# A change to a kernel

A Trainium2 kernel in raw Bass. Each change is traced through the code before it is run; then its result is given, and at the end why.

## The inputs

From the reference program:

~~~python
kernel_name = 'mk_adj_ffn_d4_adj_r2_9c57df'
~~~

The reference program's inputs, by name, type and shape:

~~~text
x: float32 [16, 512, 128]
adj: float32 [512, 512]
L0_gnn_Wg0: float32 [128, 128]
L0_gnn_bg0: float32 [128]
L0_gnn_Wg1: float32 [128, 128]
L0_gnn_bg1: float32 [128]
L0_gnn_Wih: float32 [4, 512, 128]
L0_gnn_Whh: float32 [4, 512, 128]
L0_gnn_bih: float32 [4, 512]
L0_gnn_bhh: float32 [4, 512]
L0_ffn_router_w1: float32 [128, 64]
L0_ffn_router_b1: float32 [64]
L0_ffn_router_w2: float32 [64, 6]
L0_ffn_router_b2: float32 [6]
L0_ffn_expert_w1: float32 [6, 128, 128]
L0_ffn_expert_b1: float32 [6, 128]
L0_ffn_expert_w2: float32 [6, 128, 128]
L0_ffn_expert_b2: float32 [6, 128]
L0_ffn_expert_w3: float32 [6, 128, 128]
L0_ffn_expert_b3: float32 [6, 128]
L1_gnn_W1: float32 [128, 128]
L1_gnn_b1: float32 [128]
L1_gnn_W2: float32 [128, 128]
L1_gnn_b2: float32 [128]
L1_ffn_W_fx: float32 [128, 512]
L1_ffn_b_fx: float32 [512]
L1_ffn_W_x: float32 [128, 512]
L1_ffn_b_x: float32 [512]
L1_ffn_W_slice: float32 [64, 64]
L1_ffn_b_slice: float32 [64]
L1_ffn_W_q: float32 [64, 64]
L1_ffn_W_k: float32 [64, 64]
L1_ffn_W_v: float32 [64, 64]
L1_ffn_W_out: float32 [512, 128]
L1_ffn_b_out: float32 [128]
L1_ffn_temperature: float32 [1, 8, 1, 1]
L2_gnn_W: float32 [128, 128]
L2_gnn_a: float32 [256, 1]
L2_ffn_router_w: float32 [32, 128]
L2_ffn_router_b: float32 [32]
L2_ffn_W1: float32 [32, 128, 32]
L2_ffn_b1: float32 [32, 32]
L2_ffn_W2: float32 [32, 32, 128]
L2_ffn_b2: float32 [32, 128]
L3_gnn_alpha_train: float32 [512]
L3_gnn_w: float32 [128, 128]
L3_gnn_d: float32 [128]
L3_gnn_fc_in_w: float32 [128, 128]
L3_gnn_fc_in_b: float32 [128]
L3_ffn_sW1: float32 [128, 128]
L3_ffn_sb1: float32 [128]
L3_ffn_sW2: float32 [128, 128]
L3_ffn_sb2: float32 [128]
L3_ffn_sW3: float32 [128, 128]
L3_ffn_sb3: float32 [128]
L3_ffn_eW1: float32 [4, 128, 128]
L3_ffn_eb1: float32 [4, 128]
L3_ffn_eW2: float32 [4, 128, 64]
L3_ffn_eb2: float32 [4, 64]
L3_ffn_eW3: float32 [4, 64, 128]
L3_ffn_eb3: float32 [4, 128]
L3_ffn_gW: float32 [128, 4]
L3_ffn_gb: float32 [4]
~~~

## The kernel

This version passes the check below. Parts that the changes do not touch are left out, as marked.

~~~python
from contextlib import ExitStack
import concourse.bass as bass
from concourse import mybir
F32 = mybir.dt.float32
U32 = mybir.dt.uint32
ALU = mybir.AluOpType
ACT = mybir.ActivationFunctionType
AX = mybir.AxisListType
N = 512
B = 16
D = 128
TILES = B * N // 128
class Shared:
    pass
class Common:
# ... lines 16 to 21 left out
    def sb(self, ctx, name, shape, dt=F32):
        return ctx.enter_context(self.nc.sbuf_tensor(name, shape, dt))
    def scope(self, ctx, stage):
        def sb(name, shape, dt=F32):
            return self.sb(ctx, f"{stage}_{name}", shape, dt)
        def sem(name):
            s = ctx.enter_context(self.nc.semaphore(f"{stage}_{name}"))
            self.used.append(s)
            return s
        self.used = []
        return sb, sem
    def block(self, ctx):
        ctx.callback(self.clear, list(self.used))
        return ctx.enter_context(self.nc.Block())
# ... lines 36 to 39 left out
                def _(sp):
                    for s in used:
                        sp.sem_clear(s)
# ... lines 43 to 49 left out
def rsqrt_step(v, y, x, tmp):
    v.tensor_tensor(tmp, y, y, ALU.mult)
    v.drain()
    v.tensor_tensor(tmp, tmp, x, ALU.mult)
    v.drain()
    v.tensor_scalar(tmp, tmp, -0.5, 1.5, ALU.mult, ALU.add)
    v.drain()
    v.tensor_tensor(y, y, tmp, ALU.mult)
    v.drain()
def laplacian_and_tridiagonal(nc, C, adj, adjT, G):
    with ExitStack() as ctx:
        sb, sem = C.scope(ctx, "tri")
# ... lines 62 to 74 left out
        CH = [sb(f"cur_hot{i}", [128, 4, 2]) for i in range(2)]
# ... lines 76 to 83 left out
        red = sb("red", [128, 4, 2])
        row = sb("row", [128, N])
        lrow = sb("lrow", [2 * PANEL, N])
        rrow = sb("rrow", [2 * PANEL, N])
        raw = sb("raw", [128, N, 3])
        alphas = sb("alphas", [128, N])
# ... lines 90 to 96 stand in the diff
            sem(n) for n in ("cur_ready", "tails_ready", "sums_ready", "row_ready"))
        row_copied = sem("row_copied")
        norm_ready = sem("norm_ready")
        chain_ready, scaled, applied, kept, pair_ready, pair_turned = (
            sem(n) for n in ("chain_ready", "scaled", "applied", "kept", "pair_ready", "pair_turned"))
# ... lines 102 to 112 left out
        def before(i):
            return (sum(n for _, n, _ in PANELS[:i]), sum(n * (4 - ph) for ph, n, _ in PANELS[:i]))
        def leaves(i):
            return i in (0, 1, 2, 4)
        def column(m, ph, k):
            return m[:, ph:4, bass.ds(k, 1)].rearrange("p b o -> p (b o)")
        block = C.block(ctx)
        @block.sync
# ... lines 121 to 128 stand in the diff
            pool.memset(C.ones[:, :], 1.0)
            pool.memset(below[:, :, :], 1.0)
            pool.memset(onehot[:, :, :], 0.0)
            pool.memset(ident4[:, :, :], 0.0)
            pool.drain()
            pool.affine_select(out=C.ident[:, :], in_=C.ident[:, :], compare_op=ALU.not_equal, fill=1.0,
                               base=0, pattern=[[-1, 128]], channel_multiplier=1)
            pool.affine_select(out=below[:, :, :], in_=below[:, :, :], compare_op=ALU.is_gt, fill=0.0,
                               base=-1, pattern=[[128, 4], [-1, N]], channel_multiplier=1)
            pool.affine_select(out=onehot[:, :, :], in_=onehot[:, :, :], compare_op=ALU.not_equal, fill=1.0,
                               base=-1, pattern=[[128, 4], [-1, N]], channel_multiplier=1)
            pool.affine_select(out=ident4[:, :, :], in_=ident4[:, :, :], compare_op=ALU.not_equal, fill=1.0,
                               base=0, pattern=[[128, 4], [-1, N]], channel_multiplier=1)
# ... lines 142 to 149 left out
        def _(pe):
# ... lines 151 to 164 left out
            def step(i, ph, q, j):
# ... lines 166 to 169 left out
                def wide(b):
# ... lines 171 to 220 left out
            for i, (ph, count, n) in enumerate(PANELS):
# ... lines 222 to 224 left out
                if leaves(i):
# ... lines 226 to 229 left out
                    pe.wait_ge(panel_copied, done + sum(leaves(h) for h in range(i)) + 1)
# ... lines 231 to 238 left out
        def _(act):
            act.wait_ge(deg_ready, 1)
            act.activation(dinv[:, :], deg[:, :], ACT.Sqrt).then_inc(deg_root, 1)
# ... lines 242 to 244 left out
            def rows_copied(n, c0, c1):
                act.mul(lrow[0:2 * n, c0:c1], P8[0:2 * n, 6, c0:c1], -1.0)
                act.copy(rrow[0:2 * n, c0:c1], P8[0:2 * n, 7, c0:c1]).then_inc(panel_copied, 1)
            def step(i, ph, q, j):
# ... lines 249 to 251 left out
                act.activation(root, n2, ACT.Sqrt, bias=tiny[:, :]).then_inc(norm_ready, 1)
# ... lines 253 to 257 left out
                if j == 0:
                    act.wait_ge(panel_turned, q + (before(i)[0] + sum(leaves(h) for h in range(i)) + 1))
# ... lines 260 to 268 left out
                act.copy(alphas[:, bass.ds(k, 1)], row[:, bass.ds(k + 1, 1)]).then_inc(kept, 1)
                act.wait_ge(pair_ready, k + 1)
                act.copy(ZU[:, own, 2 + 2 * j], Z[:, own, j, 1]).then_inc(pair_turned, 1)
            for i, (ph, count, n) in enumerate(PANELS):
# ... lines 273 to 275 left out
                if leaves(i):
                    act.wait_ge(panel_turned, before(i)[0] + count + sum(leaves(h) for h in range(i)) + 1)
                    rows_copied(n, 128 * ph, 128 * ph + 128)
        @block.vector
        def _(v):
# ... lines 281 to 325 left out
            def step(i, ph, q, j):
# ... lines 327 to 332 left out
                v.wait_ge(norm_ready, k + 1)
# ... lines 334 to 426 left out
UP = 2.0 ** 40
ROUNDS = 44
NB = N // LEAF
def lane_blocks(n):
    out = []
    for g in range(4):
        step = min(n, 128)
        for p in range(0, 128, step):
            out.append((p, p + step, g, (128 * g + p) // n))
    return out
def level_matrices(nc, C, G):
    with ExitStack() as ctx:
        sb, sem = C.scope(ctx, "lvl")
# ... lines 440 to 442 left out
        block = C.block(ctx)
# ... lines 444 to 486 left out
        self.lv, self.n = lv, N >> lv
        self.al = C.sb(ctx, f"al{lv}", [128, self.n, 4])
        self.lo = C.sb(ctx, f"lo{lv}", [128, 4])
        self.width = C.sb(ctx, f"width{lv}", [128, 1])
# ... lines 491 to 495 left out
def bracket_all(nc, C, G, levels, scratch):
    J, CE = SECTIONS, 16
    W = CE * J
    LOW = len(levels) - 1
# ... lines 500 to 504 left out
    for L in levels:
# ... lines 506 to 508 left out
    with ExitStack() as ctx:
        sb, sem = C.scope(ctx, "st")
# ... lines 511 to 530 left out
        kk, kk2, lo, red = (sb(n, [128, LOW, CE]) for n in ("kk", "kk2", "lo", "red"))
        pidx, half = sb("pidx", [128, 5]), sb("half", [128, 1])
        width, bnd = sb("width", [128, LOW]), sb("bnd", [128, LOW])
# ... lines 534 to 538 left out
        add = sb("add", [128, 7, 128], BF)
# ... lines 540 to 548 left out
        for L in levels:
            o, e = level_rows(L.lv)
            m, n, q = e - o, L.n, L.n // CE
            for far in range(2):
                p0 = (64 if L.lv else 0) + 32 * far
# ... lines 554 to 558 left out
        block = C.block(ctx)
        def sums(c):
            return P8[:, c % 3, 0:2 * W]
        def staging(lv):
            at = ring[32 * (lv % 4):32 * (lv % 4) + 1, :, :].rearrange("p t w -> p (t w)")
            return at[:, 4 * N * (lv // 4):4 * N * (lv // 4 + 1)].rearrange("p (r n) -> p r n", r=4)
        def row(t):
            return ring[:, (t - 1) % RING, :] if t else first_row[:, :]
        @block.gpsimd
        def _(pool):
# ... lines 569 to 578 left out
            def eye(at):
                pool.affine_select(out=at, in_=at, compare_op=ALU.not_equal, fill=1.0, base=0, pattern=[[-1, 32]],
                                   channel_multiplier=1)
# ... lines 582 to 599 left out
        def _(sp):
            sp.wait_ge(rows_made, 1)
            for L in levels:
                sp.dma_start(scratch[32 + 4 * L.lv:36 + 4 * L.lv, 0:N].unsqueeze(0),
                             staging(L.lv)).then_inc(staged, 16)
            sp.wait_ge(staged, 16 * len(levels))
            for at, src in loads:
                sp.dma_start(at, src).then_inc(loaded, 16)
            sp.wait_ge(lows_made, 1)
            for L in levels:
                at = lo[64:96, L.lv - 1, :] if L.lv else lo[0:32, 0, :]
                sp.dma_start(scratch[L.lv, 0:N].rearrange("(p c) -> p c", c=CE), at).then_inc(lows_out, 16)
            sp.wait_ge(lows_out, 16 * len(levels))
            for L in levels:
                sp.dma_start(L.lo[:, :], scratch[L.lv, 0:N].rearrange("(g p) -> p g", p=128),
                             allow_slow_non_contiguous=True).then_inc(lows_in, 16)
            sp.wait_ge(lows_in, 16 * len(levels))
        @block.tensor
        def _(pe):
# ... lines 619 to 629 left out
            def run(base, ebase):
                for c in range(PAIRS + 1):
                    if c < PAIRS:
                        if c >= 3:
                            pe.wait_ge(same_made, base + c - 2)
                            pe.nop(nofuse=True)
                        pe.wait_ge(signed, base + c + 1)
# ... lines 637 to 648 left out
                    if c:
                        pe.wait_ge(same_made, base + c)
# ... lines 651 to 672 left out
        def _(act):
            def run(base):
                for c in range(PAIRS + 1):
                    if c < PAIRS:
                        r = 2 * c % RING
                        act.wait_ge(pair_made, base + c + 1)
                        act.activation(sgn[:, c % 8, :, :], ring[:, r:r + 2, :], ACT.Sign).then_inc(signed, 1)
                    if c:
                        act.wait_ge(summed, base + c)
                        act.activation(flat(same[:, (c - 1) % 4, :, :]), sums(c - 1), ACT.Abs).then_inc(same_made, 1)
            run(0)
            with act.Fori(0, FINE) as rd:
                run(rd * PAIRS + PAIRS)
        @block.vector
        def _(v):
# ... lines 688 to 695 left out
            for L in levels:
                lv, n = L.lv, L.n
                p = 32 * (lv % 4)
                to, sq = staging(lv), ab[p:p + 1, :]
# ... lines 700 to 749 left out
            def run(base, ebase):
                near = {}
                p1, p2 = row(0), row(0)
# ... lines 753 to 772 left out
                for t in range(1, HALF + 1):
# ... lines 774 to 776 left out
                    if t % 2 and c >= RING // 2:
                        v.wait_ge(signed, base + c - RING // 2 + 1)
# ... lines 779 to 820 left out
                    if scales:
# ... lines 822 to 826 left out
                        p1, p2 = pair[:, 1, :], pair[:, 0, :]
                    else:
                        p1, p2 = row(t), p1
# ... lines 830 to 843 left out
            def totals(passes):
                v.wait_ge(counted, passes)
                v.tensor_copy(tot[64:128, :, :], counts[64:128, 0:LOW, 0:W])
                v.tensor_reduce(tot[0:64, 0, :], counts[0:64, 0:LOW + 1, 0:W].rearrange("p s w -> p w s"), AX.X, ALU.add)
# ... lines 848 to 850 left out
            def narrow():
                tt(red[:, :, :], red[:, :, :], width[:, :].unsqueeze(2).broadcast_to([128, LOW, CE]), ALU.mult)
                d()
                tt(lo[:, :, :], lo[:, :, :], red[:, :, :], ALU.add)
# ... lines 855 to 858 left out
            for i in range(LOW):
                tt(under[:, :, :], tot[:, i, :].unsqueeze(1).broadcast_to([128, CE, W]),
                   kk2[:, i, :].unsqueeze(2).broadcast_to([128, CE, W]), ALU.is_le)
                d()
                v.tensor_reduce(red[:, i, :], under[:, :, :], AX.X, ALU.add)
                d()
            narrow()
            with v.Fori(0, FINE) as rd:
                ts(width[:, :], width[:, :], 1.0 / (J + 1), None, ALU.mult)
                d()
                tt(jw[:, :, :], jj[:, :].unsqueeze(1).broadcast_to([128, LOW, J]),
                   width[:, :].unsqueeze(2).broadcast_to([128, LOW, J]), ALU.mult)
                d()
                tt(x[:, :, :, :], lo[:, :, :].unsqueeze(3).broadcast_to(four),
                   jw[:, :, :].unsqueeze(2).broadcast_to(four), ALU.add)
# ... lines 874 to 876 left out
                tt(le, tot[:, :, :].rearrange("p s (c j) -> p s c j", j=J),
                   kk2[:, :, :].unsqueeze(3).broadcast_to(four), ALU.is_le)
                d()
                v.tensor_reduce(red[:, :, :], le, AX.X, ALU.add)
# ... lines 881 to 1003 stand in the diff
        sb, sem = C.scope(ctx, "leaf")
        de = sb("de", [NB, 2, M])
        flip, sgf, nsgf = (sb(n, [NB, 1]) for n in ("flip", "sgf", "nsgf"))
        D = sb("d", [NB, M])
        E2 = sb("e2", [NB, M + 1])
# ... lines 1009 to 1026 left out
        d2, uv, vu, sp, sps, rot2 = (sb(n, [NB, 2]) for n in ("d2", "uv", "vu", "sp", "sps", "rot2"))
# ... lines 1028 to 1036 left out
        block = C.block(ctx)
        @block.sync
        def _(sp_):
            sp_.dma_start(scratch[0:1, 0:N], G.DA[0:1, lvl, :]).then_inc(row_out, 16)
            sp_.dma_start(scratch[1:2, 0:N], G.EA[0:1, lvl, :]).then_inc(row_out, 16)
# ... lines 1042 to 1052 left out
            for b in range(NB):
                p = M * b % 128
                sp_.dma_start(G.ZR[p:p + M, M * b // 128, M * b:M * (b + 1)], zs[b, :, :]).then_inc(z_in, 16)
            sp_.wait_ge(z_in, 16 * (NB + 1))
        @block.scalar
        def _(act):
            with act.Fori(0, ROUNDS) as rd:
                act.wait_ge(shift_asked, rd + 1)
                act.activation(rout[:, :], rin[:, :], ACT.Sqrt).then_inc(shift_rooted, 1)
                act.wait_ge(bulk_asked, rd + 1)
                act.activation(rt32[:, :], sq[:, :], ACT.Sqrt).then_inc(bulk_rooted, 1)
# ... lines 1064 to 1303 left out
def level_signs(nc, C, G, lv):
# ... lines 1305 to 1307 left out
    with ExitStack() as ctx:
        sb, sem = C.scope(ctx, f"sg{lv}")
# ... lines 1310 to 1314 left out
        if not leaf:
# ... lines 1316 to 1325 left out
            base = sb("base", [128, 4])
# ... lines 1327 to 1331 left out
        block = C.block(ctx)
        @block.tensor
        def _(pe):
            for g in range(4):
                transposed(pe, P8[:, g, :], G.ZR, C.ident, g).then_inc(turned, 1)
# ... lines 1337 to 1360 left out
        def _(act):
            for g in range(4):
                act.wait_ge(turned, g + 1)
                act.copy(cols[:, g, :], P8[:, g, :]).then_inc(cols_copied, 1)
            if leaf:
                return
            for g in range(4):
                act.wait_ge(tau_ready, g + 1)
                act.activation(it[:, :], tau2[:, :], ACT.Sqrt).then_inc(tau_rooted, 1)
        @block.vector
        def _(v):
            def tt(*a):
                v.tensor_tensor(*a)
                v.drain()
            def ts(*a):
                v.tensor_scalar(*a)
                v.drain()
            def stt(*a):
                v.scalar_tensor_tensor(*a)
                v.drain()
# ... lines 1381 to 1383 left out
            def copy(o, a):
                v.tensor_copy(o, a)
                v.drain()
# ... lines 1387 to 1394 left out
            else:
# ... lines 1396 to 1424 left out
                for g in range(4):
# ... lines 1426 to 1443 left out
                    stt(WT[:, g, :], G.ident4[:, g, :], t4[:, gs], P[:, :], ALU.mult, ALU.subtract)
# ... lines 1445 to 1450 left out
                copy(Ms[:, :, :], P8[:, 0:4, :])
# ... lines 1452 to 1455 left out
                ts(base[:, :], zq[:, :], 0.0, None, ALU.is_gt)
                ts(base[:, :], base[:, :], -2.0, 1.0, ALU.mult, ALU.add)
                v.wait_ge(pick_ready, 1)
                copy(pick[:, :], P8[:, 6, 0:4])
# ... lines 1460 to 1463 left out
                tt(t4[:, :], t4[:, :], base[:, :], ALU.subtract)
                tt(t4[:, :], t4[:, :], pick[:, :], ALU.mult)
                tt(G.SG[:, :], t4[:, :], base[:, :], ALU.add)
            v.wait_ge(cols_copied, 4)
            copy(G.SGP[:, :], G.SG[:, :])
            copy(G.ZTP[:, :, :], cols[:, :, :])
            copy(G.LAMP[:, :], G.LAM[:, :])
            if lv:
                stt(G.ZP[:, :], zn[:, :], 0.5 ** 0.5, G.SG[:, :], ALU.mult, ALU.mult)
def back_transform(nc, C, G):
    with ExitStack() as ctx:
        sb, sem = C.scope(ctx, "back")
# ... lines 1476 to 1482 left out
        T = sb("T", [128, 4, 128])
        Tt = sb("Tt", [128, 4, 128])
        X = sb("X", [128, 4, 128])
        Y = sb("Y", [128, N])
# ... lines 1487 to 1492 stand in the diff
        x_ready, x_copied, d_ready = sem("x_ready"), sem("x_copied"), sem("d_ready")
        y_ready, y_copied, y2_ready, y2_copied, u_ready, u_updated = (
            sem(x) for x in ("y_ready", "y_copied", "y2_ready", "y2_copied", "u_ready", "u_updated"))
        ut_turned, ut_copied = sem("ut_turned"), sem("ut_copied")
# ... lines 1497 to 1502 stand in the diff
            pool.memset(down[:, :, :], 0.0)
            pool.drain()
            for k in range(DOUBLINGS):
                s = 2 ** k
# ... lines 1507 to 1512 left out
                pool.affine_select(out=u4, in_=u4, compare_op=ALU.is_ge, fill=0.0, base=0,
                                   pattern=[[-2 * s, c], [0, s]], channel_multiplier=1)
                pool.affine_select(out=d4, in_=d4, compare_op=ALU.is_ge, fill=0.0, base=-s,
                                   pattern=[[-2 * s, c], [0, s]], channel_multiplier=1)
                pool.drain()
                pool.affine_select(out=u4, in_=u4, compare_op=ALU.is_ge, fill=0.0, base=s - 1,
                                   pattern=[[2 * s, c], [0, s]], channel_multiplier=-1)
                pool.affine_select(out=d4, in_=d4, compare_op=ALU.is_ge, fill=0.0, base=2 * s - 1,
                                   pattern=[[2 * s, c], [0, s]], channel_multiplier=-1)
            pool.drain().then_inc(masks_made, 1)
        @block.tensor
        def _(pe):
# ... lines 1525 to 1545 left out
            for i, k in enumerate((3, 2, 1, 0)):
# ... lines 1547 to 1576 left out
        def _(v):
# ... lines 1578 to 1604 left out
            for i in range(4):
# ... lines 1606 to 1610 left out
                tt(U[:, :, :], U[:, :, :], P8[:, 0:4, :], ALU.subtract)
# ... lines 1612 to 1628 left out
def eigenvectors(nc, C, adj, adjT, scratch, G):
    with ExitStack() as ctx:
        G.ident4 = C.sb(ctx, "ident4", [128, 4, N])
        G.V = C.sb(ctx, "V", [128, 4, N])
        G.TAU = C.sb(ctx, "TAU", [128, N])
        G.EB = C.sb(ctx, "EB", [128, N])
        G.DB = C.sb(ctx, "DB", [128, N])
        G.DA = C.sb(ctx, "DA", [128, LEVELS, N])
        G.EA = C.sb(ctx, "EA", [128, LEVELS, N])
        G.CUT = C.sb(ctx, "CUT", [128, LEVELS, N])
        G.ZR = C.sb(ctx, "ZR", [128, 4, N])
        G.LAM = C.sb(ctx, "LAM", [128, 4])
        G.LAMP = C.sb(ctx, "LAMP", [128, 4])
        G.ZP = C.sb(ctx, "ZP", [128, 4])
        G.SG = C.sb(ctx, "SG", [128, 4])
        G.SGP = C.sb(ctx, "SGP", [128, 4])
        G.ZTP = C.sb(ctx, "ZTP", [128, 4, N])
        laplacian_and_tridiagonal(nc, C, adj, adjT, G)
        level_matrices(nc, C, G)
        leaf_eigenpairs(nc, C, G, scratch)
        level_signs(nc, C, G, LEVELS - 1)
# ... lines 1650 to 1657 stand in the diff
TQ = TOK // 128
LN_EPS = 1e-5
class Normalised:
    def __init__(self, nc, C, G, sb, sem, bank=7, turn=True):
        self.C, self.G, self.bank, self.turn = C, G, bank, turn
# ... lines 1663 to 1672 left out
    def vector(self, v, b):
        x = self.rows(b)
        wide = [128, TQ, D]
        v.tensor_reduce(self.mean[:, :], x, AX.X, ALU.add)
# ... lines 1677 to 1679 left out
        v.tensor_tensor(self.xn[:, :, :], x, self.mean[:, :].unsqueeze(2).broadcast_to(wide), ALU.subtract)
# ... lines 1681 to 1683 left out
        v.tensor_reduce(self.tmp[:, :], self.sq[:, :, :], AX.X, ALU.add)
# ... lines 1685 to 1688 left out
        v.reciprocal(self.rs[:, :], self.sd[:, :])
        v.drain()
        rsqrt_step(v, self.rs[:, :], self.var[:, :], self.tmp[:, :])
        v.tensor_tensor(self.xn[:, :, :], self.xn[:, :, :], self.rs[:, :].unsqueeze(2).broadcast_to(wide), ALU.mult)
# ... lines 1693 to 1701 left out
    def root(self, act, b):
        act.wait_ge(self.var_ready, b + 1)
        act.activation(self.sd[:, :], self.var[:, :], ACT.Sqrt).then_inc(self.sd_ready, 1)
    def turned(self, act, b):
        if self.turn:
            act.wait_ge(self.xt_turned, b + 1)
            act.copy(self.xt[:, :], self.C.psum[:, self.bank, :]).then_inc(self.xt_ready, 1)
def flat(ap):
    return ap.rearrange("p a b -> p (a b)")
def gnn_lstm(nc, C, G, W):
    with ExitStack() as ctx:
        sb, sem = C.scope(ctx, "l0g")
# ... lines 1714 to 1736 left out
        block = C.block(ctx)
        @block.sync
        def _(sp):
            for dst, src in ((adjT[:, :, :], W["adjT"].rearrange("(b p) n -> p b n", p=128)),
                             (wg0[:, :], W["Wg0"]), (wg1[:, :], W["Wg1"]), (bg0[:, :], W["bg0"]), (bg1[:, :], W["bg1"]),
                             (wih[:, :, :], W["WihT"]), (whh[:, :, :], W["WhhT"]),
                             (bih[:, :, :], W["bih"]), (bhh[:, :, :], W["bhh"])):
                sp.dma_start(dst, src).then_inc(loaded, 16)
# ... lines 1745 to 1786 left out
        def _(act):
            act.wait_ge(sums_ready, 1)
            act.copy(sums[:, :], P8[0:1, 0, :]).then_inc(sums_copied, 1)
            act.wait_ge(bias_ready, 1)
            def batch(b, ahead):
                ln.turned(act, b)
                act.wait_ge(agg_ready, b + 1)
                act.copy(agg[:, :], P8[:, 0, :]).then_inc(agg_copied, 1)
# ... lines 1795 to 1797 left out
                act.copy(flat(y2[:, :, :]), P8[:, 2, :]).then_inc(y2_ready, 1)
# ... lines 1799 to 1853 left out
def mixture(nc, C, G, W, stage, hidden, E, dims):
    X = len(dims)
    with ExitStack() as ctx:
        sb, sem = C.scope(ctx, stage)
# ... lines 1858 to 1873 left out
        m4, q4, p1, p2, e4 = (sb(n, [128, TQ]) for n in ("m4", "q4", "p1", "p2", "e4"))
# ... lines 1875 to 1888 left out
        block = C.block(ctx)
        @block.sync
        def _(sp):
            for dst, src in loads:
                sp.dma_start(dst, src).then_inc(loaded, 16)
        @block.gpsimd
        def _(pool):
            pool.iota(desc[:, :], [[-1, E]], base=E, channel_multiplier=0,
                      allow_small_or_imprecise_dtypes=True).then_inc(iota_made, 1)
# ... lines 1898 to 1966 left out
        def _(v):
            def tt(*a):
                v.tensor_tensor(*a)
                v.drain()
            def ts(*a):
                v.tensor_scalar(*a)
                v.drain()
            def red(o, a, op):
                v.tensor_reduce(o, a, AX.X, op)
                v.drain()
            def wide(a):
                return a[:, :].unsqueeze(2).broadcast_to([128, TQ, E])
            v.wait_ge(iota_made, 1)
            def batch(b, ahead):
                v.wait_ge(logits_ready, b + 1)
                pl = P8[:, 6, 0:TQ * E].rearrange("p (q e) -> p q e", q=TQ)
# ... lines 1983 to 2027 left out
def gnn_spectral(nc, C, G, W):
    with ExitStack() as ctx:
        sb, sem = C.scope(ctx, "l1g")
# ... lines 2031 to 2039 left out
        block = C.block(ctx)
        @block.sync
        def _(sp):
            for dst, src in ((w1[:, :], W["W1"]), (w2[:, :], W["W2"]), (b1[:, :], W["b1"]), (b2[:, :], W["b2"])):
                sp.dma_start(dst, src).then_inc(loaded, 16)
# ... lines 2045 to 2067 left out
        def _(act):
            act.wait_ge(loaded, 64)
            def batch(b, ahead):
                ln.turned(act, b)
                act.wait_ge(agg_ready, b + 1)
                act.copy(agg[:, :], P8[:, 0, :]).then_inc(agg_copied, 1)
                act.wait_ge(lin1_ready, b + 1)
                act.activation(h[:, :], P8[:, 1, :], ACT.Relu, bias=b1[:, :]).then_inc(h_ready, 1)
                act.wait_ge(lin2_ready, b + 1)
                act.copy(flat(o[:, :, :]), P8[:, 2, :]).then_inc(o_ready, 1)
                if ahead:
                    ln.root(act, b + 1)
            ln.root(act, 0)
            with act.Fori(0, B - 1) as b:
                batch(b, True)
            batch(B - 1, False)
        @block.vector
        def _(v):
            def batch(b, ahead):
                v.wait_ge(agg_ready, b + 1)
                if ahead:
                    ln.vector(v, b + 1)
                v.wait_ge(y_ready, b + 1)
                x = ln.rows(b)
                v.tensor_tensor(x, x, P8[:, 3, :].rearrange("p (q d) -> p q d", q=TQ), ALU.add)
                v.drain()
                v.drain().then_inc(ln.added, 1)
            ln.vector(v, 0)
            v.drain().then_inc(ln.added, 1)
            with v.Fori(0, B - 1) as b:
                batch(b, True)
            batch(B - 1, False)
def slice_attention(nc, C, G, W):
    HEADS, DH, SL = 8, 64, 64
    HS = HEADS * SL
    with ExitStack() as ctx:
        sb, sem = C.scope(ctx, "l1f")
# ... lines 2105 to 2133 left out
        block = C.block(ctx)
# ... lines 2135 to 2137 left out
        def _(sp):
            for dst, src in loads:
                sp.dma_start(dst, src).then_inc(loaded, 16)
# ... lines 2141 to 2213 left out
        def _(act):
            def batch(b, ahead):
# ... lines 2216 to 2225 left out
                act.copy(vv[:, :], P8[0:64, 1, :]).then_inc(v_copied, 1)
# ... lines 2227 to 2229 left out
                act.copy(attT[:, :], P8[0:64, 3, :]).then_inc(attT_copied, 1)
                act.wait_ge(os_ready, b + 1)
                act.copy(osT[:, :], P8[0:64, 4, :]).then_inc(os_copied, 1)
# ... lines 2233 to 2243 left out
        def _(v):
            def tt(*a):
                v.tensor_tensor(*a)
                v.drain()
            def ts(*a):
                v.tensor_scalar(*a)
                v.drain()
            def red(o, a, op):
# ... lines 2252 to 2264 left out
            wide = [128, TQ * HEADS, SL]
            w3 = wgt[:, :, :].rearrange("p q n -> p (q n)").rearrange("p (r g) -> p r g", g=SL)
            def batch(b, ahead):
                v.wait_ge(logits_ready, b + 1)
                pl = P8[:, 0:4, :].rearrange("p q n -> p (q n)").rearrange("p (r g) -> p r g", g=SL)
# ... lines 2270 to 2314 left out
def graph_attention(nc, C, G, W):
    with ExitStack() as ctx:
        sb, sem = C.scope(ctx, "l2g")
# ... lines 2318 to 2333 left out
        block = C.block(ctx)
        @block.sync
        def _(sp):
            for dst, src in ((w[:, :], W["W"]), (wT[:, :], W["WT"]),
                             (mask[:, :, :], W["adj"].rearrange("(b p) n -> p b n", p=128))):
                sp.dma_start(dst, src).then_inc(loaded, 16)
            sp.dma_start(a[:, :], W["a"]).then_inc(loaded, 16)
# ... lines 2341 to 2368 left out
        def _(act):
            def batch(b, ahead):
                ln.turned(act, b)
                act.wait_ge(lin_ready, b + 1)
                act.copy(flat(wh[:, :, :]), P8[:, 0, :])
                act.copy(s2[:, :], P8[:, 2, :])
                act.copy(s1[:, :], P8[:, 1, 0:TQ])
                act.drain().then_inc(lin_copied, 1)
                act.wait_ge(e_ready, b + 1)
                for i in range(TQ):
                    act.activation(att[:, i, :], e[:, i, :], ACT.Exp, bias=nm[:, i:i + 1], accum_out=rs[:, i:i + 1])
                act.drain().then_inc(att_ready, 1)
                if ahead:
                    ln.root(act, b + 1)
                for j in range(4):
                    act.wait_ge(turned, 4 * b + j + 1)
                    act.copy(attT[:, j, :], P8[:, 3 + j, :]).then_inc(turn_copied, 1)
            ln.root(act, 0)
            with act.Fori(0, B - 1) as b:
                batch(b, True)
            batch(B - 1, False)
        @block.vector
        def _(v):
            def tt(*a):
                v.tensor_tensor(*a)
                v.drain()
# ... lines 2395 to 2425 left out
def routed_experts(nc, C, G, W):
    E, HE = 32, 32
    CH = E * HE // 128
    with ExitStack() as ctx:
        sb, sem = C.scope(ctx, "l2f")
# ... lines 2431 to 2445 left out
        block = C.block(ctx)
        @block.sync
        def _(sp):
            for dst, src in ((rw[:, :], W["rw"]), (rb[:, :], W["rb"]), (w1[:, :], W["w1"]), (b1[:, :], W["b1"]),
                             (w2[:, :, :], W["w2"]), (b2[:, :], W["b2"])):
                sp.dma_start(dst, src).then_inc(loaded, 16)
        @block.gpsimd
        def _(pool):
            pool.iota(desc[:, :], [[-1, E]], base=E, channel_multiplier=0, allow_small_or_imprecise_dtypes=True)
            pool.memset(spread[:, :, :, :], 0.0)
            pool.drain()
            pool.affine_select(out=spread[:, :, :, :], in_=spread[:, :, :, :], compare_op=ALU.not_equal, fill=1.0,
                               base=0, pattern=[[-4, CH], [-1, 4], [0, HE]], channel_multiplier=1)
            pool.drain().then_inc(masks_made, 1)
# ... lines 2460 to 2491 left out
        def _(act):
            act.wait_ge(loaded, 16 * 6)
            def batch(b, ahead):
                ln.turned(act, b)
                act.wait_ge(oh_turned, b + 1)
                act.copy(ohT[:, :], P8[0:E, 1, :]).then_inc(oh_copied, 1)
                for c in range(CH):
                    act.wait_ge(h_ready, b * CH + c + 1)
                    if c >= 2:
                        act.wait_ge(masked, b * CH + c - 1)
                    act.activation(hc[c % 2][:, :], P8[:, 2 + c % 2, :], ACT.Relu, bias=b1[:, c:c + 1]).then_inc(h_active, 1)
                if ahead:
                    ln.root(act, b + 1)
            ln.root(act, 0)
            with act.Fori(0, B - 1) as b:
                batch(b, True)
            batch(B - 1, False)
        @block.vector
        def _(v):
            v.wait_ge(masks_made, 1)
            def batch(b, ahead):
                v.wait_ge(logits_ready, b + 1)
                pl = P8[:, 0, 0:TQ * E].rearrange("p (q e) -> p q e", q=TQ)
# ... lines 2515 to 2535 left out
def diffusion(nc, C, G, W):
    STEPS = 8
    DT = 1.0 / STEPS
    with ExitStack() as ctx:
        sb, sem = C.scope(ctx, "l3g")
# ... lines 2541 to 2554 left out
        block = C.block(ctx)
        SN = STEPS + 1
        @block.sync
        def _(sp):
            for dst, src in ((M[:, :, :], W["adjT"].rearrange("(b p) n -> p b n", p=128)), (alpha[:, :], W["alpha"]),
                             (wT[:, :], W["wT"]), (dcl[:, :], W["d"]), (fcT[:, :], W["fcT"]), (fcb[:, :], W["fcb"])):
                sp.dma_start(dst, src).then_inc(loaded, 16)
# ... lines 2562 to 2587 left out
        def _(act):
            act.wait_ge(alpha_ready, 1)
            act.activation(car[:, :], P8[:, 0, :], ACT.Sigmoid).then_inc(alpha_active, 1)
            def batch(b, ahead):
                ln.turned(act, b)
                if ahead:
                    ln.root(act, b + 1)
                with act.Fori(0, STEPS) as s:
                    act.wait_ge(turned, b * SN + s + 1)
                    act.copy(flat(h[:, :, :]), P8[:, 3, :]).then_inc(h_copied, 1)
            ln.root(act, 0)
            with act.Fori(0, B - 1) as b:
                batch(b, True)
            batch(B - 1, False)
        @block.vector
        def _(v):
            def tt(*a):
                v.tensor_tensor(*a)
                v.drain()
            def ts(*a):
                v.tensor_scalar(*a)
                v.drain()
# ... lines 2610 to 2644 left out
def store(nc, C, G, out):
    with ExitStack() as ctx:
        sb, sem = C.scope(ctx, "end")
        stored = sem("stored")
        block = C.block(ctx)
        @block.sync
        def _(sp):
            sp.dma_start(out.rearrange("(t p) d -> p t d", p=128), G.X[:, :, :]).then_inc(stored, 16)
            sp.wait_ge(stored, 16)
# ... lines 2654 to 2669 left out
        C = Common(nc, ctx)
        G = Shared()
        G.X = C.sb(ctx, "X", [128, TILES, D])
        G.U = C.sb(ctx, "U", [128, 4, N])
        G.UT = C.sb(ctx, "UT", [128, 4, N])
        scratch = nc.dram_tensor("scratch", (N, N), F32, kind="Internal").ap()
        G.x_dram = W["x"]
# ... lines 2677 to 2679 left out
def layouts(i):
    import numpy as np
    i = {k: np.asarray(a) for k, a in i.items()}
    def row(a):
        return a.reshape(1, -1)
# ... lines 2685 to 2738 left out
~~~

## The check

Each version is built for the chip and then run in the instruction-level simulator with its race detector on. The run must end, and the outputs must be finite and agree with the reference within bounds. A version can fail by a data race, a semaphore race, a deadlock, NaN or inf, wrong values, a read of memory that it has not written, or a refusal by the build. The simulator fills memory that was never written with NaN and refuses most reads of bytes that still belong to an earlier tile.

## Change 1, to the kernel above

~~~diff
--- before.py
+++ after.py
@@ -90,7 +90,6 @@
         dn = sb("dn", [128, N])
         loaded = sem("adj_loaded")
         masks_made = sem("masks_made")
-        x_loaded = sem("x_loaded")
         deg_ready, deg_root, dinv_ready, dinv_row_ready, lap_ready, lap_placed = (
             sem(n) for n in ("deg_ready", "deg_root", "dinv_ready", "dinv_row_ready", "lap_ready", "lap_placed"))
         cur_ready, tails_ready, sums_ready, row_ready = (
@@ -121,8 +120,6 @@
         def _(sp):
             sp.dma_start(adj_sb[:, :, :], adj.rearrange("(b p) n -> p b n", p=128)).then_inc(loaded, 16)
             sp.dma_start(adjT_sb[:, :, :], adjT.rearrange("(b p) n -> p b n", p=128)).then_inc(loaded, 16)
-            sp.dma_start(G.X[:, :, :], G.x_dram.rearrange("(t p) d -> p t d", p=128)).then_inc(x_loaded, 16)
-            sp.wait_ge(x_loaded, 16)
         @block.gpsimd
         def _(pool):
             pool.memset(C.ident[:, :], 0.0)
@@ -881,123 +878,171 @@
                 d()
                 narrow()
             d().then_inc(lows_made, 1)
-def level_vectors(nc, C, G, L):
-    n, lv = L.n, L.lv
-    al, lo, width = L.al, L.lo, L.width
+def steps_of(levels):
+    starts, widths, at = [], [], 0
+    for t in range(N):
+        w = 8 * sum(L.n > t for L in levels)
+        starts.append(at)
+        widths.append(w)
+        at += w
+    pieces = {}
+    for L in levels:
+        marks = [0] + sorted(K.n for K in levels if K.n <= L.n)
+        pieces[L.lv] = [(t0, t1, starts[t0] + 8 * L.lv, widths[t0]) for t0, t1 in zip(marks, marks[1:])]
+    return starts, widths, pieces, at
+def vectors_all(nc, C, G, levels):
+    starts, widths, pieces, total = steps_of(levels)
+    BIG = 2.0 ** 100
     with ExitStack() as ctx:
-        sb, sem = C.scope(ctx, f"ev{lv}")
-        ax = sb("ax", [128, n, 28])
-        e2 = sb("e2", [128, n, 4])
-        r = sb("r", [128, 8])
-        u = sb("u", [128, 8])
-        idx = sb("idx", [128, n])
-        red = sb("red", [128, 4])
-        nrm = sb("nrm", [128, 4])
-        tmp4 = sb("tmp4", [128, 4])
+        sb, sem = C.scope(ctx, "ev")
+        Q = G.X[:, :, :].rearrange("p a b -> p (a b)")
+        E = sb("E", [128, 16 * N])
+        axs = sb("axs", [128, sum(L.n for L in levels), 4])
+        wide = sb("wide", [128, N, 8])
+        e2 = wide[:, :, 0:4]
+        r, u = sb("r", [128, 40]), sb("u", [128, 40])
+        idx = sb("idx", [128, N])
+        red, nrm, tmp4 = sb("red", [128, 4]), sb("nrm", [128, 4]), sb("tmp4", [128, 4])
         iota_made = sem("iota_made")
+        squares_ready, squares_spread = sem("squares_ready"), sem("squares_spread")
         norm2_ready, norm_ready = sem("norm2_ready"), sem("norm_ready")
         block = C.block(ctx)
+        ax_of, o = {}, 0
+        for L in levels:
+            ax_of[L.lv] = axs[:, o:o + L.n, :]
+            o += L.n
+        def stretch(m, lv, piece):
+            t0, t1, at, w = piece
+            return m[:, at - 8 * lv:at - 8 * lv + (t1 - t0) * w].rearrange("p (t w) -> p t w", w=w)[:, :, 8 * lv:8 * lv + 8]
+        def backwards(a, n, t0, t1):
+            return a[:, n - t1:n - t0, :][:, ::-1, :]
         @block.gpsimd
         def _(pool):
-            pool.iota(idx[:, :], [[-1, n]], base=n, channel_multiplier=0,
+            pool.iota(idx[:, :], [[-1, N]], base=N, channel_multiplier=0,
                       allow_small_or_imprecise_dtypes=True).then_inc(iota_made, 1)
         @block.scalar
         def _(act):
-            act.wait_ge(norm2_ready, 1)
-            act.activation(nrm[:, :], red[:, :], ACT.Sqrt).then_inc(norm_ready, 1)
+            for i, L in enumerate(levels):
+                act.wait_ge(squares_ready, i + 1)
+                for t0, t1, at, w in pieces[L.lv]:
+                    to = stretch(E, L.lv, (t0, t1, at, w))
+                    act.copy(to[:, :, 0:4], e2[:, t0:t1, :])
+                    t2 = min(t1, L.n - 1)
+                    act.copy(to[:, 0:t2 - t0, 4:8], backwards(e2, L.n - 1, t0, t2))
+                act.drain().then_inc(squares_spread, 1)
+            for i in range(len(levels)):
+                act.wait_ge(norm2_ready, i + 1)
+                act.activation(nrm[:, :], red[:, :], ACT.Sqrt).then_inc(norm_ready, 1)
         @block.vector
         def _(v):
             tt, ts, stt, d = v.tensor_tensor, v.tensor_scalar, v.scalar_tensor_tensor, v.drain
+            v.memset(E[:, :], 1.0)
+            d()
+            for i, L in enumerate(levels):
+                n, lv, al, lo = L.n, L.lv, L.al, L.lo
+                ax = ax_of[lv]
+                if i:
+                    v.wait_ge(squares_spread, i)
+                for p0, p1, g, k in lane_blocks(n):
+                    v.tensor_copy(al[p0:p1, :, g], G.DA[p0:p1, lv, k * n:(k + 1) * n])
+                    ts(e2[p0:p1, 0:n, g], G.EA[p0:p1, lv, k * n:(k + 1) * n], UP, None, ALU.mult)
+                stt(lo[:, :], L.width[:, :].broadcast_to([128, 4]), 0.5, lo[:, :], ALU.mult, ALU.add)
+                d()
+                ts(tmp4[:, :], lo[:, :], UP, None, ALU.mult)
+                tt(e2[:, 0:n, :], e2[:, 0:n, :], e2[:, 0:n, :], ALU.mult)
+                d()
+                stt(ax, al[:, :, :], UP, tmp4[:, :].unsqueeze(1).broadcast_to([128, n, 4]), ALU.mult, ALU.subtract)
+                ts(e2[:, 0:n, :], e2[:, 0:n, :], 1.0, None, ALU.max)
+                d().then_inc(squares_ready, 1)
+                for t0, t1, at, w in pieces[lv]:
+                    to = stretch(Q, lv, (t0, t1, at, w))
+                    v.tensor_copy(to[:, :, 0:4], ax[:, t0:t1, :])
+                    v.tensor_copy(to[:, :, 4:8], backwards(ax, n, t0, t1))
+                d()
+            v.wait_ge(squares_spread, len(levels))
+            def row(m, t, w):
+                return m[:, starts[t]:starts[t] + w]
+            def guarded(t):
+                stt(row(Q, t, widths[t]), row(Q, t, widths[t]), 0.0, row(Q, t, widths[t]), ALU.is_equal, ALU.add)
+            guarded(0)
+            d()
+            for t in range(1, N):
+                w = widths[t]
+                v.reciprocal(r[:, 0:w], row(Q, t - 1, w))
+                d()
+                tt(u[:, 0:w], r[:, 0:w], row(E, t - 1, w), ALU.mult)
+                d()
+                tt(row(Q, t, w), row(Q, t, w), u[:, 0:w], ALU.subtract)
+                d()
+            qs, es = Q[:, 0:total], E[:, 0:total]
+            ts(qs, qs, BIG, -BIG, ALU.min, ALU.max)
+            stt(es, qs, 0.0, es, ALU.is_equal, ALU.mult)
+            d()
+            stt(qs, es, 1.0 / BIG, qs, ALU.mult, ALU.add)
+            d()
             v.wait_ge(iota_made, 1)
+            for i, L in enumerate(levels):
+                n, lv, al = L.n, L.lv, L.al
+                ax, q8 = ax_of[lv], wide[:, 0:n, :]
+                e8 = E[:, 0:8 * n].rearrange("p (t w) -> p t w", w=8)
+                g4 = E[:, 8 * n:12 * n].rearrange("p (t w) -> p t w", w=4)
+                f4 = E[:, 12 * n:16 * n].rearrange("p (t w) -> p t w", w=4)
+                for piece in pieces[lv]:
+                    v.tensor_copy(q8[:, piece[0]:piece[1], :], stretch(Q, lv, piece))
+                for p0, p1, g, k in lane_blocks(n):
+                    ts(al[p0:p1, :, g], G.EA[p0:p1, lv, k * n:(k + 1) * n], -UP, None, ALU.mult)
+                d()
+                tt(g4, q8[:, :, 0:4], q8[:, ::-1, 4:8], ALU.add)
+                d()
+                tt(g4, g4, ax, ALU.subtract)
+                d()
+                stt(g4, g4, -1.0, g4, ALU.mult, ALU.max)
+                v.reciprocal(q8, q8)
+                d()
+                v.tensor_reduce(red[:, :], g4.rearrange("p t g -> p g t"), AX.X, ALU.min)
+                d()
+                tt(g4, g4, red[:, :].unsqueeze(1).broadcast_to([128, n, 4]), ALU.is_equal)
+                tt(ax, q8[:, :, 0:4], al[:, :, :], ALU.mult)
+                d()
+                tt(g4, g4, idx[:, N - n:N].unsqueeze(2).broadcast_to([128, n, 4]), ALU.mult)
+                v.memset(f4[:, 0:1, :], 0.0)
+                tt(f4[:, 1:n, :], q8[:, n - 2::-1, 4:8], al[:, 0:n - 1, :], ALU.mult)
+                d()
+                v.tensor_reduce(red[:, :], g4.rearrange("p t g -> p g t"), AX.X, ALU.max)
+                d()
+                tt(g4, g4, red[:, :].unsqueeze(1).broadcast_to([128, n, 4]), ALU.is_equal)
+                d()
+                for g in range(4):
+                    v.tensor_tensor_scan(e8[:, :, g], f4[:, :, g], g4[:, :, g], 0.0, ALU.mult, ALU.add)
+                    v.tensor_tensor_scan(e8[:, ::-1, 4 + g], ax[:, ::-1, g], g4[:, ::-1, g], 0.0, ALU.mult, ALU.add)
+                d()
+                tt(f4, e8[:, :, 0:4], e8[:, :, 4:8], ALU.add)
+                d()
+                tt(f4, f4, g4, ALU.subtract)
+                d()
+                tt(g4, f4, f4, ALU.mult)
+                d()
+                v.tensor_reduce(red[:, :], g4.rearrange("p t g -> p g t"), AX.X, ALU.add)
+                d().then_inc(norm2_ready, 1)
+                v.wait_ge(norm_ready, i + 1)
+                v.reciprocal(nrm[:, :], nrm[:, :])
+                d()
+                rsqrt_step(v, nrm[:, :], red[:, :], tmp4[:, :])
+                tt(al[:, :, :], f4, nrm[:, :].unsqueeze(1).broadcast_to([128, n, 4]), ALU.mult)
+                d()
+def level_placed(nc, C, G, L):
+    n = L.n
+    with ExitStack() as ctx:
+        sb, sem = C.scope(ctx, f"pl{L.lv}")
+        block = C.block(ctx)
+        @block.vector
+        def _(v):
+            v.memset(G.ZR[:, :, :], 0.0)
+            v.tensor_copy(G.LAM[:, :], L.lo[:, :])
+            v.drain()
             for p0, p1, g, k in lane_blocks(n):
-                v.tensor_copy(al[p0:p1, :, g], G.DA[p0:p1, lv, k * n:(k + 1) * n])
-            ts(width[:, :], width[:, :], 0.5, None, ALU.mult)
-            d()
-            ts(lo[:, :], lo[:, :], width[:, :], None, ALU.add)
-            d()
-            v.tensor_copy(G.LAM[:, :], lo[:, :])
-            d()
-            ts(lo[:, :], lo[:, :], UP, None, ALU.mult)
-            ts(al[:, :, :], al[:, :, :], UP, None, ALU.mult)
-            for p0, p1, g, k in lane_blocks(n):
-                ts(e2[p0:p1, :, g], G.EA[p0:p1, lv, k * n:(k + 1) * n], UP, None, ALU.mult)
-            d()
-            tt(e2[:, :, :], e2[:, :, :], e2[:, :, :], ALU.mult)
-            d()
-            ts(e2[:, :, :], e2[:, :, :], 1.0, None, ALU.max)
-            d()
-            q8 = ax[:, 0:n, 0:8]
-            axr = ax[:, 0:n, 8:12]
-            e8 = ax[:, 0:n, 12:20]
-            g4 = ax[:, 0:n, 20:24]
-            f4 = ax[:, 0:n, 24:28]
-            tt(axr, al[:, :, :], lo[:, :].unsqueeze(1).broadcast_to([128, n, 4]), ALU.subtract)
-            v.tensor_copy(e8[:, :, 0:4], e2[:, :, :])
-            if n > 1:
-                v.tensor_copy(e8[:, 0:n - 1, 4:8], e2[:, n - 2::-1, :])
-            v.memset(e8[:, n - 1:n, 4:8], 1.0)
-            d()
-            v.tensor_copy(q8[:, :, 0:4], axr)
-            v.tensor_copy(q8[:, :, 4:8], axr[:, ::-1, :])
-            d()
-            stt(q8[:, 0, :], q8[:, 0, :], 0.0, q8[:, 0, :], ALU.is_equal, ALU.add)
-            d()
-            v.reciprocal(r[:, 0:8], q8[:, 0, :])
-            d()
-            for t in range(1, n):
-                tt(u[:, 0:8], r[:, 0:8], e8[:, t - 1, :], ALU.mult)
-                d()
-                tt(u[:, 0:8], q8[:, t, :], u[:, 0:8], ALU.subtract)
-                d()
-                stt(q8[:, t, :], u[:, 0:8], 0.0, u[:, 0:8], ALU.is_equal, ALU.add)
-                d()
-                if t < n - 1:
-                    v.reciprocal(r[:, 0:8], q8[:, t, :])
-                    d()
-            tt(g4, q8[:, :, 0:4], q8[:, ::-1, 4:8], ALU.add)
-            d()
-            tt(g4, g4, axr, ALU.subtract)
-            d()
-            stt(g4, g4, -1.0, g4, ALU.mult, ALU.max)
-            d()
-            v.tensor_reduce(red[:, :], g4.rearrange("p t g -> p g t"), AX.X, ALU.min)
-            d()
-            tt(g4, g4, red[:, :].unsqueeze(1).broadcast_to([128, n, 4]), ALU.is_equal)
-            d()
-            tt(g4, g4, idx[:, :].unsqueeze(2).broadcast_to([128, n, 4]), ALU.mult)
-            d()
-            v.tensor_reduce(red[:, :], g4.rearrange("p t g -> p g t"), AX.X, ALU.max)
-            d()
-            tt(g4, g4, red[:, :].unsqueeze(1).broadcast_to([128, n, 4]), ALU.is_equal)
-            v.reciprocal(q8, q8)
-            d()
-            for p0, p1, g, k in lane_blocks(n):
-                ts(al[p0:p1, :, g], G.EA[p0:p1, lv, k * n:(k + 1) * n], -UP, None, ALU.mult)
-            d()
-            tt(axr, q8[:, :, 0:4], al[:, :, :], ALU.mult)
-            v.memset(f4[:, 0:1, :], 0.0)
-            tt(f4[:, 1:n, :], q8[:, n - 2::-1, 4:8], al[:, 0:n - 1, :], ALU.mult)
-            d()
-            for g in range(4):
-                v.tensor_tensor_scan(e8[:, :, g], f4[:, :, g], g4[:, :, g], 0.0, ALU.mult, ALU.add)
-                v.tensor_tensor_scan(e8[:, ::-1, 4 + g], axr[:, ::-1, g], g4[:, ::-1, g], 0.0, ALU.mult, ALU.add)
-            d()
-            tt(f4, e8[:, :, 0:4], e8[:, :, 4:8], ALU.add)
-            d()
-            tt(f4, f4, g4, ALU.subtract)
-            d()
-            tt(g4, f4, f4, ALU.mult)
-            d()
-            v.tensor_reduce(red[:, :], g4.rearrange("p t g -> p g t"), AX.X, ALU.add)
-            d().then_inc(norm2_ready, 1)
-            v.memset(G.ZR[:, :, :], 0.0)
-            v.wait_ge(norm_ready, 1)
-            v.reciprocal(nrm[:, :], nrm[:, :])
-            d()
-            rsqrt_step(v, nrm[:, :], red[:, :], tmp4[:, :])
-            for p0, p1, g, k in lane_blocks(n):
-                ts(G.ZR[p0:p1, g, k * n:(k + 1) * n], f4[p0:p1, :, g], nrm[p0:p1, g:g + 1], None, ALU.mult)
-            d()
+                v.tensor_copy(G.ZR[p0:p1, g, k * n:(k + 1) * n], L.al[p0:p1, :, g])
+            v.drain()
 def leaf_eigenpairs(nc, C, G, scratch):
     M = LEAF
     with ExitStack() as ctx:
@@ -1487,6 +1532,7 @@
         Y2 = sb("Y2", [128, N])
         U, UT, V = G.U, G.UT, G.V
         masks_made = sem("masks_made")
+        x_loaded = sem("x_loaded")
         sign_row, scaled = sem("sign_row"), sem("scaled")
         vt_turned, vt_copied = sem("vt_turned"), sem("vt_copied")
         gram_ready, factor_ready = sem("gram_ready"), sem("factor_ready")
@@ -1497,6 +1543,10 @@
         uu_ready, uu_copied, step_ready, stepped = sem("uu_ready"), sem("uu_copied"), sem("step_ready"), sem("stepped")
         block = C.block(ctx)
         uu = VT
+        @block.sync
+        def _(sp):
+            sp.dma_start(G.X[:, :, :], G.x_dram.rearrange("(t p) d -> p t d", p=128)).then_inc(x_loaded, 16)
+            sp.wait_ge(x_loaded, 16)
         @block.gpsimd
         def _(pool):
             pool.memset(up[:, :, :], 0.0)
@@ -1650,8 +1700,9 @@
         with ExitStack() as level_ctx:
             levels = [Level(C, level_ctx, lv) for lv in range(LEVELS - 1)]
             bracket_all(nc, C, G, levels, scratch)
+            vectors_all(nc, C, G, levels)
             for L in levels[::-1]:
-                level_vectors(nc, C, G, L)
+                level_placed(nc, C, G, L)
                 level_signs(nc, C, G, L.lv)
         back_transform(nc, C, G)
 TOK = 512
~~~

### Trace

**Step 1. The hunks in order.**
- Tridiagonal stage, semaphores: `x_loaded` is removed.
- Tridiagonal stage, sync block: the load of `G.X` and its `wait_ge(x_loaded, 16)` are removed.
- `level_vectors` is replaced by `steps_of`, `vectors_all` and `level_placed`. New buffers are `E` [128, 8192], `axs`, `wide` [128, 512, 8] with `e2` inside it, and `r`/`u` [128, 40]. `Q` is a view of `G.X`. New semaphores are `squares_ready` and `squares_spread`; `norm2_ready` and `norm_ready` now count per level.
- `back_transform`: a new semaphore `x_loaded` and a new sync block that loads `G.X` and waits for it.
- `eigenvectors`: one `vectors_all` call, then `level_placed` and `level_signs` per level.

**Step 2. Removed load.** Only the removed semaphore's wait goes. The waits on `loaded` belong to engines in left-out lines and do not change. Does anything need x before `back_transform`? Apart from `vectors_all`, whose `Q` holds its own values there, the printed stages in between do not read `G.X`, and the old level code did not either. The new load is waited on with 16 in its own block, and `x_loaded` is made before `C.block`, so it is in the clear list. The last user of `Q` is in an earlier block. Closed on the printed lines.

**Step 3. Level count and layout.** The `LEVELS` constant is not printed, but `r` of 40 and `pidx` of 5 suggest five levels: n = 512, 256, 128, 64, 32. Then `widths[0]` = 40, `widths[32]` = 32, `widths[511]` = 8, and `total` = 8·992 = 7936. `G.X` holds 64·128 = 8192 elements, and `E` holds 8192. For lv 0 the pieces are 0–32, 32–64, 64–128, 128–256 and 256–512; for lv 4 there is only 0–32. `stretch` subtracts `8 * lv`, reaches `starts[t0]`, and takes columns 8lv..8lv+8 of w. In bounds.

**Step 4. Space.** New per partition: 32768 + 15872 + 16384 + 2048 + 320 + 48 = 67440 bytes. The old stage at n = 512 took 57344 + 8192 + 2048 + 112 = 67696 bytes. The need shrinks.

**Step 5. Reversed copies.** `backwards(ax, n, t0, t1)` gives ax[n-1-t]. `backwards(e2, L.n - 1, t0, t2)` gives e2[n-2-t] for t up to n-2; in the last piece for n = 32, t2 = 31 and the slice is 0..31. Entry n-1 of columns 4:8 keeps the 1.0 of `v.memset(E[:, :], 1.0)`. That matches the old contents.

**Step 6. Handshake over `e2` and `E`.** Can Vector overwrite `e2` while Scalar copies it? For i = 1 Vector first runs `v.wait_ge(squares_spread, 1)`, and Scalar posts that with `act.drain().then_inc(squares_spread, 1)` after the copies of level 0. The memset of `E` is drained before the first `squares_ready`. Before the recurrence, `v.wait_ge(squares_spread, len(levels))` covers all of Scalar's writes. No gap and no cycle: Scalar at trip i needs i+1, which Vector posts after waiting only for i.

**Step 7. Vector preparation per level.** `al`, `e2` and `lo` are written, then `d()`. Next come `tmp4` from `lo` and the square of `e2`, then `d()`. Next come `ax` from `al` and `tmp4`, and the max on `e2`, then `d()`. `lo` stays unscaled, so the later `v.tensor_copy(G.LAM[:, :], L.lo[:, :])` is right. Each dependent pair has a drain.

**Step 8. Recurrence.** At t = 1, w = 40: `reciprocal` into `r`, `d()`, `u` from `r` and row 0 of `E`, `d()`, row 1 of `Q`, `d()`. At t = 32, w = 32 drops lv 4. At t = 511, w = 8. All ordered. An exact zero pivot is no longer guarded inside the loop: by the arithmetic alone, 1/0 gives inf, the next pivot becomes -inf, and its reciprocal is -0, so no NaN follows in it. The clamp at ±2^100 and the replacement by E/2^100 come only afterwards. Whether such a zero occurs depends on data, so this is at most a possible E.

**Step 9. The clean-up after the loop.** The lines are
`ts(qs, qs, BIG, -BIG, ALU.min, ALU.max)`
`stt(es, qs, 0.0, es, ALU.is_equal, ALU.mult)`
`d()`.
Here `ts` and `stt` are bare aliases from `tt, ts, stt, d = v.tensor_tensor, v.tensor_scalar, ...`, with no drain inside, unlike the wrappers in `level_signs`. The first writes columns 0..7935 of `G.X`; the second reads the same columns. Is anything between them? There is no `d()`, wait or semaphore. "VectorE: DVE Perf Modes" in the Trainium skill states that the automatic pipeline flush does not make a same-engine read-after-write safe, and that the tail of a just-written tile was read stale. Clamping does not change which elements are zero, so old and new data would give the same comparison, but the overlapping accesses stay unordered. This is a read-after-write race, met once on every run.

**Step 10. Contrast with the neighbours.** The `d()` before the `ts` orders the last row. The `d()` after the `stt` orders `stt(qs, es, 1.0 / BIG, ...)`. Only the one pair is bare.

**Step 11. Per-level tail.** `stt(g4, ...)` beside `reciprocal(q8, q8)` is disjoint, and so is `tt(g4, ... is_equal)` beside `tt(ax, ...)`. The memset of `f4[:, 0:1, :]` and the write of `f4[:, 1:n, :]` do not overlap. `e8`, `g4` and `f4` tile `E` as 0:8n, 8n:12n and 12n:16n, ending at 8192 for n = 512. `idx[:, N - n:N]` gives n..1, as before. For the norms, Scalar's trip i+1 waits for `norm2_ready` i+2, which Vector posts after finishing with `nrm` of level i. No further race.

**Step 12. `level_placed`.** The memset of `G.ZR` is drained before the copies. The values in `L.al` were drained in the earlier block. The stage has no semaphores, so `clear` gets an empty list; part of its body is left out, but the printed loop over `used` would do nothing.

**Step 13. Weighing.** The arithmetic, indices, space and cross-engine waits hold. The missing drain between the clamp and the zero test on `qs` is certain and independent of data. The unguarded zero pivot is only possible, and a stale read at that pair would barely change values. The forecast is a data race report on `G.X` within the Vector engine.

Verdict before the run: it fails with a data race (chance of passing: 7 in 100).

### Result

The version failed with a data race.

~~~text
RaceCondition: Single-core race (core 0)
READ(X) without proper synchronization with prior op WRITE(X) which is DVE instruction #29888, but this READ is only synchronized with DVE instructions through #29887.
Prior Instruction I-21580 : DVE TensorScalarPtr out=[dt.float32@X_set:[[8192, 128], [1, 7936]]] in=[dt.float32@X_set:[[8192, 128], [1, 7936]], 1267650600228229400000000000000, -1267650600228229400000000000000] op0=AluOpType.min reverse0=False op1=AluOpType.max reverse1=False apply_transpose=False is_tensor_scalar_addr=False is_scalar_tensor_tensor=False is_tensor_tensor_scan=False negate_second_output=False 
Current Instruction I-21581 : DVE TensorScalarPtr out=[dt.float32@ev_E_set:[[8192, 128], [1, 7936]]] in=[dt.float32@X_set:[[8192, 128], [1, 7936]], 0, dt.float32@ev_E_set:[[8192, 128], [1, 7936]]] op0=AluOpType.is_equal reverse0=False op1=AluOpType.mult reverse1=False apply_transpose=False is_tensor_scalar_addr=False is_scalar_tensor_tensor=True is_tensor_tensor_scan=False negate_second_output=False 
~~~

## Trying a fix

Step 9 found this fault. The write, Vector instruction #29888 (I-21580), is the `min`/`max` clamp of 7936 columns of `X`; I-21581 is the `is_equal` read into `ev_E`, synchronized only through #29887. A repair can supply a drain between these two lines.

~~~diff
--- before.py
+++ after.py
@@ -977,4 +977,5 @@
             qs, es = Q[:, 0:total], E[:, 0:total]
             ts(qs, qs, BIG, -BIG, ALU.min, ALU.max)
+            d()
             stt(es, qs, 0.0, es, ALU.is_equal, ALU.mult)
             d()
~~~

The added `d()` orders the clamp before the zero test, and the existing drains order the steps after it. No semaphore count, buffer or value changes. The other printed dependent pairs of `vectors_all` and `level_placed` have a drain or a wait between them. What remains is risk the race hid: an unguarded zero pivot whose replacement by E/2^100 could spoil a norm, or a clash in left-out lines. Both seem less likely than a pass. Chance of passing: 89 in 100.

The patched version passed the check.

The pass confirms that the missing drain was the only fault the check met; the patched version was not run on a chip. The patch cures the ordering fault and adds no more order than the pair needs. It keeps the whole change. A drain is not the only repair: a semaphore that the clamp increments on completion, with a wait on it before the zero test, would order the pair as well. The printed lines show no other place to mend.

## Why change 1 failed

The rule comes from the message, and the Trainium skill's page "VectorE: DVE Perf Modes" agrees: a Vector instruction that reads what the previous one wrote needs an explicit order.

Before the change this pair did not exist. `level_vectors` guarded each pivot inside its loop, with a `d()` after the subtraction and another after the guard.

On a chip the read could be stale. In this pair a stale value appears harmless by the code: clamping at plus or minus 2^100 neither creates nor removes a zero, and only the comparison with 0.0 is taken from `qs`. That is not run.

The trace in hindsight. Steps 9 and 10 decided it and hold. The message confirms the pair and the missing synchronization; that the names are bare aliases is read from the code.

Step 3 took five levels from the sizes of `r` and `pidx`, since `LEVELS` is not printed; the column count in the message bears it out. Step 12 rested partly on left-out lines of `clear`. The unguarded zero pivot of step 8 also stands in the patched version, which passes the check with it; that does not show that a zero ever arises.

To carry over. When a rewrite strings Vector instructions through bare aliases with hand-placed drains, check every read for an earlier write of the same bytes with no drain or semaphore wait between them, adjacent or not, even where a stale value would give the same result.
